# A change to a kernel

A Trainium2 kernel in Tile for eight cores. Each change is traced through the code before it is run; then its result is given, and at the end why.

## The reference

~~~python
import numpy as np
import jax
import jax.numpy as jnp
def _softmax(x, axis=-1):
    return jax.nn.softmax(x, axis=axis)
def _gelu(x):
    return jax.nn.gelu(x, approximate=True)
def _silu(x):
    return jax.nn.silu(x)
def _sigmoid(x):
    return jax.nn.sigmoid(x)
def _layernorm(x, axis=-1, eps=1e-05):
    m = jnp.mean(x, axis=axis, keepdims=True)
    v = jnp.var(x, axis=axis, keepdims=True)
    return (x - m) / jnp.sqrt(v + eps)
def _scatter_add(tgt, idx, src, axis=0):
    return tgt.at[idx].add(src)
def _segment_sum(src, seg, n):
    return jax.ops.segment_sum(src, seg, n)
kernel_name = 'mk_seq_postln_d1_jaxref_r8_7190a7'
def setup_float32(seed: int=0):
    np.random.seed(seed)
    _w = jnp.asarray
    def _L0_attn_setup():
        import jax, jax.numpy as jnp
        import numpy as np
        B, T, C, H = (2, 256, 128, 16)
        R = 32
        LORA_SCALE = 0.5
        HD = C // H
        def lora_linear(x, w, b, la, lb):
            return x @ w.T + b + LORA_SCALE * (x @ la.T @ lb.T)
        key = jax.random.key(0)
        ks = jax.random.split(key, 8)
        std = 0.02
        return {'x': jax.random.normal(ks[0], (B, T, C), jnp.float32), 'w_attn': jax.random.normal(ks[1], (3 * C, C), jnp.float32) * std, 'b_attn': jnp.zeros((3 * C,), jnp.float32), 'la_attn': jax.random.normal(ks[2], (R, C), jnp.float32) * std, 'lb_attn': jax.random.normal(ks[3], (3 * C, R), jnp.float32) * std, 'w_proj': jax.random.normal(ks[4], (C, C), jnp.float32) * std, 'b_proj': jnp.zeros((C,), jnp.float32), 'la_proj': jax.random.normal(ks[5], (R, C), jnp.float32) * std, 'lb_proj': jax.random.normal(ks[6], (C, R), jnp.float32) * std}
    _L0_attn_in = _L0_attn_setup()
    def _L0_ffn_setup():
        import jax, jax.numpy as jnp
        import numpy as np
        NUM_EXPERTS = 8
        TOP_K = 2
        B, T, D, F = (4, 256, 128, 352)
        key = jax.random.key(0)
        ks = jax.random.split(key, 5)
        return {'x': jax.random.normal(ks[0], (B, T, D), dtype=jnp.float32), 'router_w': jax.random.normal(ks[1], (D, NUM_EXPERTS), dtype=jnp.float32) * 0.02, 'gate_proj': jax.random.normal(ks[2], (NUM_EXPERTS, D, F), dtype=jnp.float32) * 0.02, 'up_proj': jax.random.normal(ks[3], (NUM_EXPERTS, D, F), dtype=jnp.float32) * 0.02, 'down_proj': jax.random.normal(ks[4], (NUM_EXPERTS, F, D), dtype=jnp.float32) * 0.02}
    _L0_ffn_in = _L0_ffn_setup()
    _d = {'L0_attn_x': _L0_attn_in['x'], 'L0_attn_w_attn': _L0_attn_in['w_attn'], 'L0_attn_b_attn': _L0_attn_in['b_attn'], 'L0_attn_la_attn': _L0_attn_in['la_attn'], 'L0_attn_lb_attn': _L0_attn_in['lb_attn'], 'L0_attn_w_proj': _L0_attn_in['w_proj'], 'L0_attn_b_proj': _L0_attn_in['b_proj'], 'L0_attn_la_proj': _L0_attn_in['la_proj'], 'L0_attn_lb_proj': _L0_attn_in['lb_proj'], 'L0_ffn_router_w': _L0_ffn_in['router_w'], 'L0_ffn_gate_proj': _L0_ffn_in['gate_proj'], 'L0_ffn_up_proj': _L0_ffn_in['up_proj'], 'L0_ffn_down_proj': _L0_ffn_in['down_proj']}
    _x0 = _d['L0_attn_x']
    _d['L0_attn_x'] = jax.random.normal(jax.random.fold_in(jax.random.key(0), 1), (4, 512, 128), dtype=_x0.dtype)
    del _x0
    return _d
def reference_float32(L0_attn_x, L0_attn_w_attn, L0_attn_b_attn, L0_attn_la_attn, L0_attn_lb_attn, L0_attn_w_proj, L0_attn_b_proj, L0_attn_la_proj, L0_attn_lb_proj, L0_ffn_router_w, L0_ffn_gate_proj, L0_ffn_up_proj, L0_ffn_down_proj):
    def _L0_attn_ref(x, w_attn, b_attn, la_attn, lb_attn, w_proj, b_proj, la_proj, lb_proj):
        import jax, jax.numpy as jnp
        import numpy as np
        B, T, C, H = (2, 256, 128, 16)
        R = 32
        LORA_SCALE = 0.5
        HD = C // H
        def lora_linear(x, w, b, la, lb):
            return x @ w.T + b + LORA_SCALE * (x @ la.T @ lb.T)
        Bsz, Tlen, Cdim = x.shape
        qkv = lora_linear(x, w_attn, b_attn, la_attn, lb_attn)
        q, k, v = jnp.split(qkv, 3, axis=2)
        rs = lambda t: t.reshape(Bsz, Tlen, H, HD).transpose(0, 2, 1, 3)
        q, k, v = (rs(q), rs(k), rs(v))
        att = jnp.einsum('bhqd,bhkd->bhqk', q, k) * (1.0 / np.sqrt(HD))
        causal = jnp.tril(jnp.ones((Tlen, Tlen), dtype=bool))
        att = jnp.where(causal[None, None], att, -jnp.inf)
        att = jax.nn.softmax(att, axis=-1)
        y = jnp.einsum('bhqk,bhkd->bhqd', att, v)
        y = y.transpose(0, 2, 1, 3).reshape(Bsz, Tlen, Cdim)
        return lora_linear(y, w_proj, b_proj, la_proj, lb_proj)
    def _L0_ffn_ref(x, router_w, gate_proj, up_proj, down_proj):
        import jax, jax.numpy as jnp
        import numpy as np
        NUM_EXPERTS = 8
        TOP_K = 2
        B, T, D, F = (4, 256, 128, 352)
        scores = jnp.einsum('btd,de->bte', x, router_w).astype(jnp.float32)
        probs = jax.nn.softmax(scores, axis=-1)
        routing_weights, routing_idx = jax.lax.top_k(probs, TOP_K)
        routing_weights = (routing_weights / jnp.sum(routing_weights, axis=-1, keepdims=True)).astype(x.dtype)
        one_hot = jax.nn.one_hot(routing_idx, NUM_EXPERTS, dtype=x.dtype)
        expert_w = jnp.einsum('btke,btk->bte', one_hot, routing_weights)
        dispatched = jnp.einsum('btd,btke->bted', x, one_hot)
        gate = jnp.einsum('bted,edf->btef', dispatched, gate_proj)
        up = jnp.einsum('bted,edf->btef', dispatched, up_proj)
        acts = jax.nn.silu(gate) * up
        expert_out = jnp.einsum('btef,efd->bted', acts, down_proj)
        return jnp.einsum('bted,bte->btd', expert_out, expert_w)
    x = L0_attn_x
    x = _layernorm(x + _L0_attn_ref(x, L0_attn_w_attn, L0_attn_b_attn, L0_attn_la_attn, L0_attn_lb_attn, L0_attn_w_proj, L0_attn_b_proj, L0_attn_la_proj, L0_attn_lb_proj), axis=-1)
    x = _layernorm(x + _L0_ffn_ref(x, L0_ffn_router_w, L0_ffn_gate_proj, L0_ffn_up_proj, L0_ffn_down_proj), axis=-1)
    return x
_drawn_inputs = setup_float32
def setup_float32(seed=0):
    import zlib
    import numpy as np
    out = dict(_drawn_inputs(seed))
    spreads = {'L0_attn_b_attn': (0.0, 0.398), 'L0_attn_b_proj': (0.0, 0.1)}
    factors = {'L0_attn_w_attn': 8.0,
     'L0_attn_la_attn': 8.0,
     'L0_attn_lb_attn': 8.0,
     'L0_attn_la_proj': 8.0,
     'L0_attn_lb_proj': 8.0,
     'L0_ffn_router_w': 8.0,
     'L0_ffn_gate_proj': 8.0,
     'L0_ffn_up_proj': 8.0,
     'L0_ffn_down_proj': 8.0}
    for name, (base, spread) in spreads.items():
        noise = np.random.default_rng([zlib.crc32(name.encode()), seed]).standard_normal(out[name].shape)
        drawn = base * np.exp(spread * noise) if base else spread * noise
        out[name] = jnp.asarray(drawn.astype(out[name].dtype))
    for name, factor in factors.items():
        out[name] = (out[name] * factor).astype(out[name].dtype)
    return out
def setup_inputs():
    return {k: jnp.asarray(v).astype(jnp.bfloat16) for k, v in setup_float32(0).items()}
def reference(**inputs):
    out = reference_float32(**{k: v.astype(jnp.float32) for k, v in inputs.items()})
    return jax.tree.map(lambda v: v.astype(jnp.bfloat16), out)
~~~

## The kernel

This version passes the check below.

~~~python
import ml_dtypes
import numpy as np
import concourse.bass as bass
import concourse.tile as tile
from concourse import mybir
from concourse.replica_groups import CCPeerInfo, PhysicalAddress, get_dma_mask_from_physical, logical_to_physical_core_id
BF = mybir.dt.bfloat16
F16 = mybir.dt.float16
F32 = mybir.dt.float32
F32R = mybir.dt.float32r
ACT = mybir.ActivationFunctionType
ALU = mybir.AluOpType
EPS = 1e-5
FALL = 8 * 352
NT = FALL // 128
def input_shard_spec():
    return {"L0_attn_x": (("core_a", "core_b"), None, None)}
def _segments(t):
    lo, hi = t * 128, t * 128 + 128
    out = []
    for e in range(lo // 352, (hi - 1) // 352 + 1):
        a, b = max(lo, e * 352), min(hi, (e + 1) * 352)
        out.append((e, a - lo, b - a))
    return out
HALF = 11
def _route(a, b):
    mask = get_dma_mask_from_physical(a.phys, b.phys)
    return CCPeerInfo(b.pnc, b.rid, mask)
def _core(arm, rank):
    return PhysicalAddress.from_phys(logical_to_physical_core_id(arm.logical - arm.logical % 8 + rank))
def _to_rank0(arm):
    return arm.logical % 8, _route(arm.pa, _core(arm, 0))
def _arrivals(arm):
    return sum(_route(_core(arm, r), arm.pa).peer_dma_mask.bit_count() for r in range(8))
SPLIT = [t for t in range(NT) if len(_segments(t)) > 1]
def kernel(tc, ins, outs):
    nc = tc.nc
    ins = {k: h[tuple(slice(None) for _ in h.shape)] for k, h in ins.items()}
    x = ins["L0_attn_x"]
    out = outs[0][:, :, :]
    ident_np = np.eye(128, dtype=ml_dtypes.bfloat16)
    r32 = np.arange(128)[:, None, None] % 32
    half = np.arange(2)[None, :, None]
    key = np.arange(128)[None, None, :]
    mrow_np = np.stack(
        [np.where(key > 2 * (32 * half + r32) + par, -1e30, 0.0) for par in range(2)], 1
    ).astype(ml_dtypes.bfloat16)
    esel_np = (key % 64 == 32 * half + r32).astype(ml_dtypes.bfloat16)
    hm_np = np.zeros((128, 10), np.float32)
    for q in range(128):
        hm_np[q, (q % 32) // 8] = 1.0 / np.sqrt(8.0)
        hm_np[q, 4 + (q % 32) // 8] = 1.0
        for vp in range(2):
            hm_np[q, 8 + vp] = -1.0 if q % 32 == 16 * (1 - vp) else 0.0
    ident_d = nc.inline_tensor(ident_np, "c_ident")
    mrow_d = nc.inline_tensor(mrow_np, "c_mrow")
    esel_d = nc.inline_tensor(esel_np, "c_esel")
    hm_d = nc.inline_tensor(hm_np, "c_hm")
    pid = nc.sync.partition_id()
    par = pid % 2
    with tc.sbuf_pool(name="sb", bufs=1) as sb, tc.psum_pool(name="ps", bufs=1) as ps, tc.manual_schedule():
        def st(name):
            return ps.tile([128, 512], F32, name=name, tag="s", bufs=6)
        ident = sb.tile([128, 128], BF, name="ident")
        wn = sb.tile([128, 4, 128], BF, name="wn")
        lbn = sb.tile([128, 4, 32], BF, name="lbn")
        la = sb.tile([32, 2, 128], BF, name="la")
        xn = sb.tile([128, 4, 128], BF, name="xn")
        xo = sb.tile([128, 2, 128], BF, name="xo")
        mrow = sb.tile([128, 2, 128], BF, name="mrow")
        esel = sb.tile([128, 2, 128], BF, name="esel")
        hm = sb.tile([128, 10], F32, name="hm")
        battn = sb.tile([1, 384], BF, name="battn")
        bproj = sb.tile([1, 128], BF, name="bproj")
        rw = sb.tile([128, 8], BF, name="rw")
        gw = sb.tile([128, FALL], BF, name="gw")
        uw = sb.tile([128, FALL], BF, name="uw")
        dw = sb.tile([128, NT, 128], BF, name="dw")
        wv_ = ins["L0_attn_w_attn"].rearrange("(t p) c -> p t c", p=128)
        xv_ = x[0].rearrange("(t p) c -> p t c", p=128)
        nc.scalar.dma_start(out=lbn[:, 0:3, :], in_=ins["L0_attn_lb_attn"].rearrange("(t p) r -> p t r", p=128))
        nc.scalar.dma_start(out=wn[:, 0:2, :], in_=wv_[:, 0:2, :])
        nc.gpsimd.dma_start(out=ident[:], in_=ident_d[:, :])
        nc.scalar.dma_start(out=xn[:, 0:2, :], in_=xv_[:, 0:2, :])
        nc.gpsimd.dma_start(out=la[:, 0, :], in_=ins["L0_attn_la_attn"])
        nc.sync.dma_start(
            out=xo[:], in_=x[0].rearrange("(t p two) c -> two p t c", p=128, two=2)[bass.ds(par, 1)].squeeze(0)
        )
        nc.gpsimd.dma_start(out=battn[:], in_=ins["L0_attn_b_attn"].unsqueeze(0))
        nc.gpsimd.dma_start(out=hm[:], in_=hm_d[:, :])
        nc.sync.dma_start(
            out=mrow[:], in_=mrow_d[:, :, :, :].rearrange("p s h c -> s p h c")[bass.ds(par, 1)].squeeze(0)
        )
        nc.gpsimd.dma_start(out=esel[:], in_=esel_d[:, :, :])
        nc.sync.dma_start(out=xn[:, 2:4, :], in_=xv_[:, 2:4, :])
        nc.sync.dma_start(out=wn[:, 2, :], in_=wv_[:, 2, :])
        nc.sync.dma_start(out=lbn[:, 3, :], in_=ins["L0_attn_lb_proj"])
        nc.sync.dma_start(out=wn[:, 3, :], in_=ins["L0_attn_w_proj"])
        nc.sync.dma_start(out=la[:, 1, :], in_=ins["L0_attn_la_proj"])
        nc.sync.dma_start(out=bproj[:], in_=ins["L0_attn_b_proj"].unsqueeze(0))
        nc.sync.dma_start(out=rw[:], in_=ins["L0_ffn_router_w"])
        nc.sync.dma_start(
            out=gw[:].rearrange("p (e f) -> p e f", e=8), in_=ins["L0_ffn_gate_proj"].rearrange("e d f -> d e f")
        )
        nc.sync.dma_start(
            out=uw[:].rearrange("p (e f) -> p e f", e=8), in_=ins["L0_ffn_up_proj"].rearrange("e d f -> d e f")
        )
        nc.sync.dma_start(
            out=dw[:], in_=ins["L0_ffn_down_proj"].rearrange("e f d -> (e f) d").rearrange("(t p) d -> p t d", p=128)
        )
        def split_down():
            for k, t in enumerate(lows):
                for h, (e, off, m) in enumerate(_segments(t)):
                    r0 = t * 128 + off - e * 352
                    nc.sync.dma_start(out=dz[off : off + m, k, h, :], in_=ins["L0_ffn_down_proj"][e, r0 : r0 + m, :])
        wu = sb.tile([128, 512], BF, name="wu")
        nc.vector.memset(wu[:], 0.0)
        onesb = sb.tile([1, 512], BF, name="onesb")
        nc.vector.memset(onesb[:], 1.0)
        ones1 = onesb[:, 0:128]
        dummy = sb.tile([128, 2], F32, name="dummy")
        nc.vector.memset(dummy[:], 0.5)
        nc.scalar.activation(out=dummy[:], in_=dummy[:], func=ACT.Exp)
        nhalf = sb.tile([128, 1], F32, name="nhalf")
        nc.vector.memset(nhalf[:], -0.5)
        zero1 = sb.tile([128, 1], F32, name="zero1")
        nc.vector.memset(zero1[:], 0.0)
        nm = sb.tile([128, 8, 2, 128], F16, name="nm")
        nc.gpsimd.memset(nm[:], 0.0)
        onesm = sb.tile([128, 4, 32], F16, name="onesm")
        nc.vector.memset(onesm[:], 0.0)
        for v in range(4):
            nc.vector.memset(onesm[:, v, 8 * v : 8 * v + 8], 1.0)
        vm = sb.tile([128, 4, 4, 128], F16, name="vm")
        nc.gpsimd.memset(vm[:], 0.0)
        uz = sb.tile([128, len(SPLIT), 2, 128], BF, name="uz")
        lows = [t for t in SPLIT if t < HALF]
        dz = sb.tile([128, len(lows), 2, 128], BF, name="dz")
        nc.gpsimd.memset(dz[:], 0.0)
        misc = ps.tile([128, 512], F32, name="misc", tag="misc", bufs=1)
        def warm(n, where=None):
            for _ in range(n):
                nc.tensor.matmul(misc[:, 384:512] if where is None else where, lhsT=wu[:, 0:128], rhs=wu[:, 0:128], start=True, stop=True)
        split_down()
        warm(23)
        ident_h = sb.tile([128, 128], F16, name="ident_h")
        ident_r = sb.tile([128, 128], F32R, name="ident_r")
        ident_2 = sb.tile([128, 128], BF, name="ident_2")
        rw_r = sb.tile([128, 8], F32R, name="rw_r")
        lbT = sb.tile([32, 512], BF, name="lbT")
        xT = sb.tile([128, 512], F32R, name="xT")
        xoT = sb.tile([128, 256], F32R, name="xoT")
        wT = sb.tile([128, 512], F32R, name="wT")
        qm = sb.tile([128, 4, 4, 64], F16, name="qm")
        kT = sb.tile([128, 512], F16, name="kT")
        def lb_t(o, t):
            nc.tensor.matmul(o, lhsT=lbn[:, t, :], rhs=ident[:], start=True, stop=True)
        def make_w(o, t):
            w_a(o, t)
            w_b(o, t)
        def w_a(o, t):
            nc.tensor.matmul(o, lhsT=wn[:, t, :], rhs=ident[:], start=True, stop=False)
        def w_b(o, t):
            nc.tensor.matmul(
                o, lhsT=la[:, 0 if t < 3 else 1, :], rhs=lbT[:, t * 128 : (t + 1) * 128], start=False, stop=True
            )
        def lora_t(t0, t1):
            o = st(f"lb{t0}")
            for t in range(t0, t1):
                lb_t(o[0:32, 128 * (t - t0) : 128 * (t - t0 + 1)], t)
            n = 128 * (t1 - t0)
            return o[0:32, 0:n], lbT[:, 128 * t0 : 128 * t0 + n]
        def x_t(src, ts, name):
            o = ps.tile([128, 2, 128], BF, name=name, tag="s", bufs=6)
            for k, t in enumerate(ts):
                nc.tensor.transpose(o[:, k, :], src[:, t, :], ident[:])
            return o
        def scores_in(name, n, col, rhs):
            o = st(name)[:, 0:n]
            nc.tensor.matmul(o, lhsT=wT[:, col : col + 128], rhs=rhs, start=True, stop=True)
            return o
        km = sb.tile([128, 4, 512], F16, name="km")
        def k_variant(v, c0, c1, eng):
            scale, bias = hm[:, 4 + v : 5 + v], hm[:, 8 + v // 2 : 9 + v // 2]
            if eng == "act":
                nc.scalar.activation(out=km[:, v, c0:c1], in_=kT[:, c0:c1], func=ACT.Identity, scale=scale, bias=bias)
            else:
                nc.gpsimd.tensor_scalar(
                    out=km[:, v, c0:c1], in0=kT[:, c0:c1], scalar1=scale, scalar2=bias, op0=ALU.mult, op1=ALU.add
                )
        def q_variant(v, qt, src, eng):
            dst = qm[:, 2 * qt : 2 * qt + 2, v, :]
            src = src.rearrange("p (b c) -> p b c", b=2)
            if eng == "dve":
                nc.vector.tensor_scalar(
                    out=dst, in0=src, scalar1=bqk[:, 0:1], scalar2=hm[:, v : v + 1], op0=ALU.add, op1=ALU.mult
                )
            else:
                nc.scalar.activation(
                    out=dst, in_=src, func=ACT.Identity, scale=hm[:, v : v + 1], bias=bq[:, v : v + 1]
                )
        bqk = sb.tile([128, 2], F32, name="bqk")
        bq = sb.tile([128, 4], F32, name="bq")
        src, dst = lora_t(0, 2)
        nc.vector.tensor_scalar(out=dst, in0=src, scalar1=0.5, scalar2=None, op0=ALU.mult)
        txa = x_t(xn, (0, 1), "txa")
        nc.scalar.copy(out=xT[:, 0:256], in_=txa[:])
        twk = ps.tile([128, 128], F32, name="twk", tag="acc0", bufs=1)[:]
        twq = st("twq")[:, 0:128]
        w_a(twk, 1)
        w_a(twq, 0)
        txo = x_t(xo, (0,), "txo")
        w_b(twk, 1)
        w_b(twq, 0)
        tb = st("tb")
        for k in range(2):
            nc.tensor.matmul(
                tb[:, k : k + 1], lhsT=battn[:, 128 * k : 128 * k + 128], rhs=onesb[:, 0:1], start=True, stop=True
            )
        nc.vector.tensor_copy(out=xoT[:, 0:128], in_=txo[:, 0, :])
        nc.scalar.copy(out=wT[:, 128:256], in_=twk)
        nc.vector.tensor_copy(out=wT[:, 0:128], in_=twq)
        nc.vector.tensor_copy(out=bqk[:], in_=tb[:, 0:2])
        nc.vector.tensor_scalar(out=bq[:], in0=hm[:, 0:4], scalar1=bqk[:, 0:1], scalar2=None, op0=ALU.mult)
        warm(6)
        tq = scores_in("tq0", 128, 0, xoT[:, 0:128])
        tk = scores_in("tk0", 256, 128, xT[:, 0:256])
        q_variant(0, 0, tq, "dve")
        nc.scalar.activation(out=kT[:, 0:256], in_=tk, func=ACT.Identity, bias=bqk[:, 1:2], scale=1.0)
        q_variant(1, 0, tq, "dve")
        q_variant(2, 0, tq, "act")
        q_variant(3, 0, tq, "act")
        nc.vector.tensor_copy(out=ident_h[:], in_=ident[:])
        tv = None
        def split_up():
            for k, t in enumerate(SPLIT):
                for h, (e, off, m) in enumerate(_segments(t)):
                    nc.gpsimd.tensor_copy(out=uz[:, k, h, off : off + m], in_=uw[:, t * 128 + off : t * 128 + off + m])
        def make_v():
            nonlocal tv
            tv = ps.tile([128, 512], F32, name="tv", tag="acc0", bufs=1)
            nc.tensor.matmul(
                tv[:].rearrange("p (j c) -> p j c", j=4), lhsT=ones1,
                rhs=battn[:, 256:384].unsqueeze(1).to_broadcast([1, 4, 128]), start=True, stop=False,
            )
            for j in range(4):
                nc.tensor.matmul(
                    tv[:, j * 128 : (j + 1) * 128], lhsT=xT[:, j * 128 : (j + 1) * 128], rhs=wT[:, 256:384],
                    start=False, stop=(j == 3),
                )
        def copy_v(v):
            src = tv[:].rearrange("p (j i w d) -> p j i w d", j=4, i=4, w=4)[:, :, :, v, :]
            dst = vm[:, :, v, :].rearrange("p j (i w d) -> p j i w d", i=4, w=4)[:, :, :, v, :]
            nc.scalar.copy(out=dst, in_=src)
        units = [(0, 0, 0), (0, 1, 0), (0, 0, 1), (0, 1, 1), (1, 0, 1), (1, 0, 0), (1, 1, 0), (1, 1, 1)]
        ptt, mtt = {}, {}
        seen = set()
        def nat_mm(tiles, off, b, vp, ip):
            n = 128 * (b + 1)
            def score(i2):
                i = 2 * ip + i2
                r = slice(32 * i, 32 * i + 32)
                nc.tensor.matmul(
                    tiles[i2][:, off : off + n],
                    lhsT=qm[r, b, 2 * vp : 2 * vp + 2, :].rearrange("p v c -> p (v c)"), rhs=kT[r, 0:n],
                    start=(off == 0), stop=False, tile_position=(32 * i, 0),
                )
            def cut(i2, h):
                i = 2 * ip + i2
                r = slice(32 * i, 32 * i + 32)
                nc.tensor.matmul(
                    tiles[i2][:, off + n - 128 : off + n], lhsT=esel[r, h, :], rhs=mrow[r, h, :],
                    start=False, stop=(h == 1 and b > 0), tile_position=(32 * i, 0),
                )
            return [(n, lambda i2=i2: score(i2)) for i2 in range(2)] + [
                (128, lambda i2=i2, h=h: cut(i2, h)) for h in range(2) for i2 in range(2)
            ]
        def nat_max(tiles, off, b, u):
            qt, vp, ip = units[u]
            n = 128 * (b + 1)
            for i2 in range(2):
                col = 32 * (2 * ip + i2) + 16 * (1 - vp)
                nc.vector.tensor_reduce(
                    out=nm[:, u, b % 2, col : col + 1], in_=tiles[i2][:, off : off + n], op=ALU.max,
                    axis=mybir.AxisListType.X,
                )
        def two(name):
            return [st(f"{name}_{i2}") for i2 in range(2)]
        def nat_parts(u):
            if u >= 8:
                return []
            qt, vp, ip = units[u]
            def both():
                t = two(f"n{u}")
                return [t] + nat_mm(t, 0, 0, vp, ip) + nat_mm(t, 128, 1, vp, ip), lambda: (
                    nat_max(t, 0, 0, u), nat_max(t, 128, 1, u)
                )
            def one(b):
                t = two(f"n{u}_{b}")
                return [t] + nat_mm(t, 0, b, vp, ip), lambda: nat_max(t, 0, b, u)
            return [both] if qt == 0 else [lambda: one(2), lambda: one(3)]
        def stage_x(u):
            if u >= 8:
                return
            qt, vp, ip = units[u]
            mp = misc[:, 0:256].rearrange("p (b c) -> p b c", b=2)
            nc.tensor.matmul(
                mp, lhsT=ident_h[:], rhs=qm[:, 2 * qt : 2 * qt + 2, 2 * vp : 2 * vp + 2, :].rearrange("p b v c -> p b (v c)"),
                start=True, stop=False,
            )
            for b in range(2):
                nc.tensor.matmul(mp[:, b, :], lhsT=nm[:, u, b, :], rhs=ident_h[:], start=False, stop=(b == 1))
            qa = sb.tile([128, 2, 128], F16, name=f"qa{u}", tag="qa", bufs=4)
            nc.scalar.copy(out=qa[:], in_=mp)
            mtt[u] = qa
        def head_blocks(qt):
            if qt == 0:
                return [(0, 0, 128, 0), (1, 128, 64, 1)]
            return [(0, 0, 128, 0), (1, 128, 128, 0), (2, 256, 128, 0), (3, 384, 64, 1)]
        def score_mm(tiles, base, u, v, first, final):
            qt, vp, ip = units[u]
            mT = mtt[u]
            blocks = head_blocks(qt)
            a = 64 * (v % 2)
            ops = []
            def mm(i2, out_, lhsT, rhs, start, stop):
                nc.tensor.matmul(
                    out_, lhsT=lhsT, rhs=rhs, start=start, stop=stop, tile_position=(32 * (2 * ip + i2), 0)
                )
            def rows(i2):
                return slice(32 * (2 * ip + i2), 32 * (2 * ip + i2) + 32)
            for j, c0, n, b0 in blocks:
                for i2 in range(2):
                    ops.append((n, lambda i2=i2, j=j, c0=c0, n=n, b0=b0: mm(
                        i2, tiles[i2][:, base + c0 : base + c0 + n].rearrange("p (b c) -> p b c", c=64),
                        km[rows(i2), v, 128 * j : 128 * j + 128], mT[rows(i2), b0:2, a : a + 64],
                        first and j == 0, False,
                    )))
                if j >= 2 * qt:
                    for h in range(2):
                        for i2 in range(2):
                            ops.append((32, lambda i2=i2, j=j, c0=c0, h=h: mm(
                                i2, tiles[i2][:, base + c0 + 32 * h : base + c0 + 32 * h + 32],
                                mrow[rows(i2), h, :], ident[rows(i2), rows(i2)],
                                False, final and h == 1 and j == blocks[-1][0],
                            )))
            return ops
        def score_parts(u):
            qt, vp, ip = units[u]
            def both():
                t = two(f"s{u}")
                def fin():
                    pT = []
                    for i2 in range(2):
                        p_ = sb.tile([128, 448], F16, name=f"pT{u}_{i2}", tag="pT", bufs=20)
                        nc.scalar.activation(out=p_[:, 0:384], in_=t[i2][:, 0:384], func=ACT.Exp)
                        pT.append(p_)
                    ptt[u] = [(pT, 0), (pT, 192)]
                return [t] + score_mm(t, 0, u, 2 * vp, True, False) + score_mm(t, 192, u, 2 * vp + 1, False, True), fin
            def one(part):
                t = two(f"s{u}_{part}")
                def fin():
                    pT = []
                    for i2 in range(2):
                        p_ = sb.tile([128, 448], F16, name=f"pT{u}_{part}_{i2}", tag="pT", bufs=20)
                        nc.scalar.activation(out=p_[:], in_=t[i2][:, 0:448], func=ACT.Exp)
                        pT.append(p_)
                    ptt.setdefault(u, []).append((pT, 0))
                return [t] + score_mm(t, 0, u, 2 * vp + part, True, True), fin
            return [both] if qt == 0 else [lambda: one(0), lambda: one(1)]
        def emit(*makers, fill=0):
            made = [m() for m in makers if m is not None]
            lists = [ops[1:] for ops, _ in made]
            if fill:
                for _ in range(fill):
                    nc.tensor.matmul(made[-1][0][0][0][:], lhsT=wu[:, 0:128], rhs=wu[:], start=True, stop=True)
            pairs = []
            for ops in lists:
                at = 0
                for n in range(0, len(ops), 2):
                    pairs.append((at, ops[n : n + 2]))
                    at += ops[n][0] + 32
            pairs.sort(key=lambda p: p[0])
            for _, pair in pairs:
                for _, f in pair:
                    f()
            for _, fin in made:
                fin()
        def stage_p(ua, ub, part):
            qt, vp, _ = units[ua]
            v = 2 * vp + part
            for j, c0, n, b0 in head_blocks(qt):
                for w in range(2):
                    for u in (ua, ub):
                        ip = units[u][2]
                        pT, base = ptt[u][part]
                        for i2 in range(2):
                            i = 2 * ip + i2
                            first = (qt, i) not in seen
                            seen.add((qt, i))
                            last = v == 3 and j == 1 + 2 * qt
                            nc.tensor.matmul(
                                acc[32 * i : 32 * i + 32, qt, w, 64 * b0 : 128],
                                lhsT=vm[:, j, v, 32 * i : 32 * i + 32] if w == 0 else onesm[:, v, :],
                                rhs=pT[i2][:, base + c0 : base + c0 + n], start=first, stop=last and w == 1,
                                tile_position=(0, 32 * i),
                            )
        rec = sb.tile([128, 2, 128], F32, name="rec")
        yT = sb.tile([128, 2, 128], F32R, name="yT")
        def normalize(qt):
            nc.vector.reciprocal(out=rec[:, qt, :], in_=acc[:, qt, 1, :])
            nc.vector.tensor_tensor(out=yT[:, qt, :], in0=acc[:, qt, 0, :], in1=rec[:, qt, :], op=ALU.mult)
        x1 = sb.tile([128, 2, 128], F32R, name="x1")
        x1T = sb.tile([128, 2, 128], BF, name="x1T")
        x1Tr = sb.tile([128, 2, 128], F32R, name="x1Tr")
        xe = sb.tile([128, 2, 8, 128], BF, name="xe")
        small = {}
        def sm(name, shape, dt=F32):
            return sb.tile(shape, dt, name=name)
        def ln_stats(zp, nm_):
            st6 = sm(f"st6{nm_}", [128, 6])
            mv = sm(f"mv{nm_}", [128, 2])
            rs = sm(f"rs{nm_}", [128, 1])
            ve = sm(f"ve{nm_}", [128, 1])
            nc.vector.bn_stats(out=st6[:], in_=zp)
            nc.vector.bn_aggr(out=mv[:], in_=st6[:])
            nc.vector.tensor_scalar(out=ve[:], in0=mv[:, 1:2], scalar1=EPS, scalar2=None, op0=ALU.add)
            nc.gpsimd.tensor_tensor(out=rs[:], in0=ve[:], in1=nhalf[:], op=ALU.pow)
            return zp, mv, rs
        def ln_apply(o, zp, mv, rs):
            nc.vector.tensor_scalar(
                out=o, in0=zp, scalar1=mv[:, 0:1], scalar2=rs[:], op0=ALU.subtract, op1=ALU.mult
            )
        def side(name, shape, qt, dt=F32):
            return st(f"{name}{qt}")[:, 0 : shape[1]]
        stats, tts, rts, wbcs, mks = {}, {}, {}, {}, {}
        def proj(q):
            proj_a(q)
            proj_b(q)
        def proj_a(q):
            z = side("z", [128, 128], q) if q == 0 else misc[:, 0:128]
            nc.tensor.matmul(z[:], lhsT=xoT[:, q * 128 : (q + 1) * 128], rhs=ident_r[:], start=True, stop=False)
            nc.tensor.matmul(z[:], lhsT=ones1, rhs=bproj[:], start=False, stop=False)
            stats[q] = z
        def proj_b(q):
            nc.tensor.matmul(stats[q], lhsT=yT[:, q, :], rhs=wT[:, 384:512], start=False, stop=True)
        def ln1_a(q):
            stats[q] = ln_stats(stats[q], f"a{q}")
        def ln1_b(q):
            ln_apply(x1[:, q, :], *stats[q])
        def x1t_mm(q):
            tts[q] = side("t4", [128, 128], q) if q == 0 else misc[:, 128:256]
            nc.tensor.matmul(tts[q], lhsT=x1[:, q, :], rhs=ident_r[:], start=True, stop=True)
        def x1t_copy(q):
            if q == 0:
                nc.vector.tensor_copy(out=x1Tr[:, q, :], in_=tts[q])
                nc.scalar.copy(out=x1T[:, q, :], in_=tts[q])
            else:
                nc.scalar.copy(out=x1T[:, q, :], in_=tts[q])
                nc.vector.tensor_copy(out=x1Tr[:, q, :], in_=tts[q])
        def do_proj(q):
            proj(q)
            ln1_a(q)
            ln1_b(q)
        def do_x1t(q):
            x1t_mm(q)
            x1t_copy(q)
        def router_mm(q):
            rts[q] = side("rt", [128, 8], q) if q == 0 else misc[:, 256:264]
            nc.tensor.matmul(rts[q], lhsT=x1Tr[:, q, :], rhs=rw_r[:], start=True, stop=True)
        def do_router(q):
            router_mm(q)
            router(q)
        def router(q):
            rt = rts[q]
            top = sm(f"top{q}", [128, 8])
            nb = sm(f"nb{q}", [128, 1])
            th = sm(f"th{q}", [128, 8])
            mk = sm(f"mk{q}", [128, 8])
            wt = sm(f"wt{q}", [128, 8], BF)
            nc.vector.max(out=top[:], in_=rt[:])
            if q == 1:
                nc.vector.tensor_scalar(
                    out=nb[:], in0=top[:, 0:1], scalar1=top[:, 1:2], scalar2=-0.5, op0=ALU.add, op1=ALU.mult
                )
                nc.vector.tensor_scalar(out=mk[:], in0=rt[:], scalar1=top[:, 1:2], scalar2=2.0, op0=ALU.is_ge, op1=ALU.mult)
                nc.scalar.activation(out=th[:], in_=rt[:], func=ACT.Tanh, bias=nb[:], scale=1.0)
                mks[q] = (th, mk)
            else:
                me = sm("me", [128, 8])
                se = sm("se", [128, 1])
                nc.vector.tensor_scalar(out=nb[:], in0=top[:, 0:1], scalar1=-1.0, scalar2=None, op0=ALU.mult)
                nc.vector.tensor_scalar(out=mk[:], in0=rt[:], scalar1=top[:, 1:2], scalar2=4.0, op0=ALU.is_ge, op1=ALU.mult)
                nc.scalar.activation(out=th[:], in_=rt[:], func=ACT.Exp, bias=nb[:], scale=1.0)
                nc.vector.tensor_tensor(out=me[:], in0=th[:], in1=mk[:], op=ALU.mult)
                nc.vector.reduce_sum(out=se[:], in_=me[:], axis=mybir.AxisListType.X)
                nc.vector.reciprocal(out=se[:], in_=se[:])
                nc.vector.tensor_scalar(out=wt[:], in0=me[:], scalar1=se[:], scalar2=4.0, op0=ALU.mult, op1=ALU.mult)
            small[q] = wt
        def router_end(q):
            th, mk = mks[q]
            nc.vector.scalar_tensor_tensor(
                out=small[q][:], in0=th[:], scalar=1.0, in1=mk[:], op0=ALU.add, op1=ALU.mult
            )
        def wbc_mm(q):
            wt = small[q]
            wbc = [
                st(f"wbc{q}_{h}")[:].rearrange("p (e c) -> p e c", e=4) if q == 0 or h == 1 else None for h in range(2)
            ]
            for e in range(0 if q == 0 else 4, 8):
                nc.tensor.matmul(
                    wbc[e // 4][:, e % 4, :], lhsT=wt[:, e : e + 1].to_broadcast([128, 128]), rhs=ident_2[:], start=True, stop=True
                )
            wbcs[q] = wbc
        def xe_mult(q, halves=(0, 1)):
            wbc = wbcs[q]
            for h in halves:
                nc.vector.tensor_tensor(
                    out=xe[:, q, 4 * h : 4 * h + 4, :], in0=wbc[h],
                    in1=x1T[:, q, :].unsqueeze(1).to_broadcast([128, 4, 128]), op=ALU.mult,
                )
        groups = [
            [list(range(g, min(g + 4, NT))) for g in range(0, NT, 4)],
            [list(range(a, min(a + 4, b))) for a0, b in ((0, HALF), (HALF, NT)) for a in range(a0, b, 4)],
        ]
        def gate(q, ts):
            g = st(f"ga{q}_{ts[0]}")
            for k, t in enumerate(ts):
                nc.tensor.matmul(
                    g[:, k * 128 : (k + 1) * 128], lhsT=gw[:, t * 128 : (t + 1) * 128], rhs=x1T[:, q, :],
                    start=True, stop=True,
                )
            n = 128 * len(ts)
            sg = sb.tile([128, 512], BF, name="sg", tag="sg", bufs=6)
            nc.scalar.activation(out=sg[:, 0:n], in_=g[:, 0:n], func=ACT.Silu)
            return sg
        def up(q, ts):
            o = st(f"up{q}_{ts[0]}")
            for k, t in enumerate(ts):
                segs = _segments(t)
                if q == 1 and t < HALF:
                    nc.tensor.matmul(
                        o[:, k * 128 : (k + 1) * 128], lhsT=uw[:, t * 128 : (t + 1) * 128], rhs=x1T[:, q, :],
                        start=True, stop=True,
                    )
                    continue
                for h, (e, off, m) in enumerate(segs):
                    w = uw[:, t * 128 : (t + 1) * 128] if len(segs) == 1 else uz[:, SPLIT.index(t), h, :]
                    nc.tensor.matmul(
                        o[:, k * 128 : (k + 1) * 128], lhsT=w, rhs=xe[:, q, e, :], start=(h == 0),
                        stop=(h == len(segs) - 1),
                    )
            return o
        def mult(q, ts, o, sg, pool=False):
            n = 128 * len(ts)
            ac = sb.tile([128, 512], BF, name="ac", tag="ac", bufs=6)
            if pool:
                uc = sb.tile([128, 512], BF, name="uc", tag="uc", bufs=2)
                nc.scalar.copy(out=uc[:, 0:n], in_=o[:, 0:n])
                nc.gpsimd.tensor_tensor(out=ac[:, 0:n], in0=uc[:, 0:n], in1=sg[:, 0:n], op=ALU.mult)
                return ac
            nc.vector.tensor_tensor(out=ac[:, 0:n], in0=o[:, 0:n], in1=sg[:, 0:n], op=ALU.mult)
            return ac
        left = {(0, False): NT, (1, True): HALF, (1, False): NT - HALF}
        def down(q, ts, ac):
            grp = (q, q == 1 and ts[0] < HALF)
            left[grp] -= len(ts)
            for k, t in enumerate(ts):
                end = left[grp] == 0 and k == len(ts) - 1
                if q == 1 and t < HALF:
                    segs = _segments(t)
                    for h, (e, off, m) in enumerate(segs):
                        nc.tensor.matmul(
                            dlow[:, e, :], lhsT=ac[:, k * 128 : (k + 1) * 128],
                            rhs=dw[:, t, :] if len(segs) == 1 else dz[:, lows.index(t), h, :],
                            start=(left[grp] + len(ts) == HALF and k == 0 and h == 0), stop=end and h == len(segs) - 1,
                        )
                    continue
                nc.tensor.matmul(
                    d_ps[q], lhsT=ac[:, k * 128 : (k + 1) * 128], rhs=dw[:, t, :],
                    start=False, stop=end,
                )
        def residual(q):
            nc.tensor.matmul(d_ps[q], lhsT=x1T[:, q, :], rhs=ident[:], start=True, stop=False)
        dsc = sb.tile([128, 4, 128], BF, name="dsc")
        def weigh_low():
            nc.vector.tensor_tensor(
                out=dsc[:], in0=dlow[:], in1=small[1][:, 0:4].unsqueeze(2).to_broadcast([128, 4, 128]), op=ALU.mult
            )
        def add_low():
            for e in range(4):
                nc.tensor.matmul(d_ps[1], lhsT=ident_2[:], rhs=dsc[:, e, :], start=False, stop=False)
        mine = sb.tile([128, 2, 128], BF, name="mine")
        every = [sb.tile([128, 8, 128], BF, name=f"every{q}") for q in range(2)]
        for q in range(2):
            nc.gpsimd.memset(every[q][:], 0.0)
        ov = out.rearrange("b (q p s) d -> q p b (s d)", q=2, s=2)
        def ln2_a(q):
            stats[q] = ln_stats(d_ps[q], f"b{q}")
        def finish_tile(q):
            zp, mv, rs = stats[q]
            if q == 0:
                mr = sm("mr", [128, 1])
                nc.gpsimd.tensor_tensor(out=mr[:], in0=mv[:, 0:1], in1=rs[:], op=ALU.mult)
                nc.gpsimd.tensor_tensor(out=mr[:], in0=zero1[:], in1=mr[:], op=ALU.subtract)
                nc.scalar.activation(out=mine[:, q, :], in_=zp, func=ACT.Identity, bias=mr[:], scale=rs[:])
            else:
                ln_apply(mine[:, q, :], zp, mv, rs)
            for arm in tc.SwitchCoreId([mybir.EngineType.Pool], n=128):
                rank, to = _to_rank0(arm)
                cc.remote_dma(
                    every[q][:, rank, :], mine[:, q, :], remote_sem=cc.sems[q], pid=to.peer_pid,
                    routing_id=to.peer_routing_id, dma_engine_mask=to.peer_dma_mask,
                )
                if rank == 0:
                    cc.wait_inc(cc.sems[q], _arrivals(arm), acquire=[every[q][:]])
            src = every[q][:].rearrange("p (b s) d -> p b (s d)", s=2)
            nc.sync.dma_start(out=ov[q][:, 0:2, :], in_=src[:, 0:2, :])
            (nc.sync if q == 0 else nc.scalar).dma_start(out=ov[q][:, 2:4, :], in_=src[:, 2:4, :])
        warm(8)
        emit(nat_parts(0)[0])
        txb = ps.tile([128, 3, 128], BF, name="txb", tag="s", bufs=6)
        for k in range(2):
            nc.tensor.transpose(txb[:, k, :], xn[:, 2 + k, :], ident[:])
        nc.tensor.transpose(txb[:, 2, :], xo[:, 1, :], ident[:])
        nc.scalar.copy(out=xT[:, 256:512], in_=txb[:, 0:2, :])
        nc.scalar.copy(out=xoT[:, 128:256], in_=txb[:, 2, :])
        lb2 = ps.tile([128, 256], F32, name="lb2", tag="acc0", bufs=1)
        for t in (2, 3):
            lb_t(lb2[0:32, 128 * (t - 2) : 128 * (t - 1)], t)
        emit(nat_parts(1)[0])
        tq1 = scores_in("tq1", 128, 0, xoT[:, 128:256])
        for v in (2, 3):
            k_variant(v, 0, 256, "pool")
        k_variant(0, 0, 256, "act")
        k_variant(1, 0, 256, "act")
        nc.scalar.mul(out=lbT[:, 256:512], in_=lb2[0:32, :], mul=0.5)
        warm(3)
        stage_x(0)
        emit(nat_parts(2)[0])
        tk1 = scores_in("tk1", 256, 128, xT[:, 256:512])
        nc.scalar.activation(out=kT[:, 256:512], in_=tk1, func=ACT.Identity, bias=bqk[:, 1:2], scale=1.0)
        q_variant(0, 1, tq1, "act")
        q_variant(1, 1, tq1, "act")
        for v in range(4):
            k_variant(v, 256, 512, "pool")
        wvp = ps.tile([128, 256], F32, name="wvp", tag="acc0", bufs=1)
        for t in (2, 3):
            make_w(wvp[:, 128 * (t - 2) : 128 * (t - 1)], t)
        def late_a():
            q_variant(2, 1, tq1, "act")
            q_variant(3, 1, tq1, "act")
            nc.scalar.copy(out=wT[:, 256:512], in_=wvp[:])
        nc.vector.tensor_copy(out=ident_r[:], in_=ident[:])
        nc.vector.tensor_scalar(out=ident_2[:], in0=ident[:], scalar1=0.25, scalar2=None, op0=ALU.mult)
        nc.vector.tensor_copy(out=rw_r[:], in_=rw[:])
        def new_acc():
            nonlocal acc
            acc = ps.tile([128, 2, 2, 128], F32, name="acc", tag="acc0", bufs=1)
        acc = None
        steps = [
            ((3, 0), (0, 0), 0, [lambda: stage_x(1), late_a]),
            ((4, 0), (1, 0), 1, [lambda: stage_x(2)]),
            ((4, 1), None, 1, [make_v, lambda: [copy_v(v) for v in range(4)], new_acc, lambda: stage_x(3)]),
            ((5, 0), (2, 0), 0, [lambda: nc.gpsimd.memset(uz[:], 0.0), split_up]),
            ((5, 1), (3, 0), 1, [lambda: stage_x(4), lambda: stage_p(0, 2, 0), lambda: stage_p(0, 2, 1)]),
            ((6, 0), (4, 0), 1, [lambda: stage_p(1, 3, 0)]),
            ((6, 1), (4, 1), 1, [lambda: stage_x(5), lambda: stage_p(1, 3, 1), lambda: normalize(0)]),
            ((7, 0), (5, 0), 1, [lambda: stage_x(6), lambda: proj(0), lambda: ln1_a(0)]),
            ((7, 1), (5, 1), 1, [lambda: ln1_b(0)]),
            (None, (6, 0), 1, [lambda: stage_p(4, 5, 0), lambda: stage_x(7), lambda: x1t_mm(0), lambda: x1t_copy(0)]),
            (None, (6, 1), 1, [lambda: stage_p(4, 5, 1), lambda: do_router(0)]),
            (None, (7, 0), 1, []),
            (None, (7, 1), 2, []),
        ]
        for nk, sk, fill, then in steps:
            emit(nat_parts(nk[0])[nk[1]] if nk else None, score_parts(sk[0])[sk[1]] if sk else None, fill=fill)
            for f in then:
                f()
        d_ps = [None, None]
        work = [(q, ts) for q in range(2) for ts in groups[q]]
        sgs, ups, acs = {}, {}, {}
        def ga(n):
            sgs[n] = gate(*work[n])
        def um(n):
            ups[n] = up(*work[n])
        def mu(n, pool=False):
            acs[n] = mult(*work[n], ups[n], sgs[n], pool)
        def mu_half(n, h):
            if h == 0:
                acs[n] = sb.tile([128, 512], BF, name="ac", tag="ac", bufs=6)
            c = slice(256 * h, 256 * h + 256)
            nc.vector.tensor_tensor(out=acs[n][:, c], in0=ups[n][:, c], in1=sgs[n][:, c], op=ALU.mult)
        def dn(n):
            down(*work[n], acs[n])
        wbc_mm(0)
        xe_mult(0)
        with tc.collective(
            replica_groups=[list(range(8))], shared_outs=[every[0][:], every[1][:]], sems=2
        ) as cc:
            stage_p(6, 7, 0)
            stage_p(6, 7, 1)
            ga(0)
            ga(1)
            proj_a(1)
            um(0)
            normalize(1)
            mu_half(0, 0)
            um(1)
            proj_b(1)
            ln1_a(1)
            mu(1, True)
            mu_half(0, 1)
            ga(2)
            ga(3)
            d_ps[0] = ps.tile([128, 128], F32, name="dps0", tag="acc0", bufs=1)[:]
            residual(0)
            um(3)
            mu(3, True)
            um(2)
            ga(4)
            ln1_b(1)
            dn(0)
            x1t_mm(1)
            mu(2)
            x1t_copy(1)
            ga(5)
            um(5)
            um(4)
            mu(4, True)
            mu(5)
            ga(6)
            router_mm(1)
            router(1)
            um(6)
            dn(1)
            router_end(1)
            ga(7)
            um(7)
            mu(7, True)
            dlow = misc[:].rearrange("p (e c) -> p e c", e=4)
            dn(2)
            wbc_mm(1)
            mu(6)
            xe_mult(1, (1,))
            ga(8)
            um(8)
            dn(5)
            ga(9)
            um(9)
            mu(8)
            ga(10)
            dn(3)
            dn(4)
            ln2_a(0)
            um(10)
            mu(9)
            dn(6)
            finish_tile(0)
            ga(11)
            dn(7)
            um(11)
            dn(8)
            mu(10)
            weigh_low()
            d_ps[1] = st("dps1")[:, 0:128]
            residual(1)
            mu(11)
            dn(9)
            dn(10)
            add_low()
            dn(11)
            ln2_a(1)
            finish_tile(1)
~~~

## The check

Each version is built for the chip and then run in the instruction-level simulator with its race detector on. The run must end, and the outputs must be finite and agree with the reference within bounds. A version can fail by a data race, a semaphore race, a deadlock, NaN or inf, wrong values, a read of memory that it has not written, or a refusal by the build. The simulator fills memory that was never written with NaN and refuses most reads of bytes that still belong to an earlier tile. Tile gives a tile its slot at its first write; tiles of one tag take their slots in the order in which the code first writes them, while other ready work may be reordered; a deadlock over slots is found when the kernel is built.

## Change 1, to the kernel above

~~~diff
--- before.py
+++ after.py
@@ -30,8 +30,8 @@
     return PhysicalAddress.from_phys(logical_to_physical_core_id(arm.logical - arm.logical % 8 + rank))
 def _to_rank0(arm):
     return arm.logical % 8, _route(arm.pa, _core(arm, 0))
-def _arrivals(arm):
-    return sum(_route(_core(arm, r), arm.pa).peer_dma_mask.bit_count() for r in range(8))
+def _arrivals(arm, ranks):
+    return sum(_route(_core(arm, r), arm.pa).peer_dma_mask.bit_count() for r in ranks)
 SPLIT = [t for t in range(NT) if len(_segments(t)) > 1]
 def kernel(tc, ins, outs):
     nc = tc.nc
@@ -609,11 +609,15 @@
             for arm in tc.SwitchCoreId([mybir.EngineType.Pool], n=128):
                 rank, to = _to_rank0(arm)
                 cc.remote_dma(
-                    every[q][:, rank, :], mine[:, q, :], remote_sem=cc.sems[q], pid=to.peer_pid,
+                    every[q][:, rank, :], mine[:, q, :], remote_sem=cc.sems[2 * q + rank // 4], pid=to.peer_pid,
                     routing_id=to.peer_routing_id, dma_engine_mask=to.peer_dma_mask,
                 )
                 if rank == 0:
-                    cc.wait_inc(cc.sems[q], _arrivals(arm), acquire=[every[q][:]])
+                    for h in range(2):
+                        cc.wait_inc(
+                            cc.sems[2 * q + h], _arrivals(arm, range(4 * h, 4 * h + 4)),
+                            acquire=[every[q][:, 4 * h : 4 * h + 4, :]],
+                        )
             src = every[q][:].rearrange("p (b s) d -> p b (s d)", s=2)
             nc.sync.dma_start(out=ov[q][:, 0:2, :], in_=src[:, 0:2, :])
             (nc.sync if q == 0 else nc.scalar).dma_start(out=ov[q][:, 2:4, :], in_=src[:, 2:4, :])
@@ -696,7 +700,7 @@
         wbc_mm(0)
         xe_mult(0)
         with tc.collective(
-            replica_groups=[list(range(8))], shared_outs=[every[0][:], every[1][:]], sems=2
+            replica_groups=[list(range(8))], shared_outs=[every[0][:], every[1][:]], sems=4
         ) as cc:
             stage_p(6, 7, 0)
             stage_p(6, 7, 1)
~~~

### Trace

1. The diff, hunk by hunk.
   - `_arrivals(arm, ranks)` gains a second argument; the sum runs over `ranks` instead of `range(8)`. No buffer is touched.
   - In `finish_tile`, `remote_sem` becomes `cc.sems[2 * q + rank // 4]`. Destination `every[q][:, rank, :]` and source `mine[:, q, :]` are as before.
   - In the same function, the one `wait_inc` on rank 0 becomes two, on `cc.sems[2 * q + h]`, each acquiring `every[q][:, 4 * h : 4 * h + 4, :]`.
   - `tc.collective(... sems=4)` replaces `sems=2`.
   - Pools, tags, PSUM banks and tile shapes do not change.

2. Signature. Does another caller still pass one argument? `_arrivals` is called only in `finish_tile`, and that line now passes `range(4 * h, 4 * h + 4)`. A fresh range is built for each call, so no iterator is exhausted between arms. `rank` comes from `arm.logical % 8`, a Python integer, so `rank // 4` is 0 or 1 at build time.

3. Semaphore indices. The calls are `finish_tile(0)` and `finish_tile(1)`.
   - q=0, ranks 0 to 3: index 0. Ranks 4 to 7: index 1.
   - q=1, ranks 0 to 3: index 2. Ranks 4 to 7: index 3.
   
   The highest index is 3, and `sems=4` gives 0 to 3. Two more semaphores are small against the 256 on the core that the Trainium skill's overview states, of which some are reserved. The waits use 2q+0 and 2q+1, the same four values, so each semaphore that a sender raises has its waiter on rank 0.

4. Counts. Can a wait ask for more than arrives, or less? A sender of rank r uses `to = _route(arm.pa, _core(arm, 0))` and passes `to.peer_dma_mask`. The receiver sums `_route(_core(arm, r), arm.pa).peer_dma_mask.bit_count()` in an arm whose rank is 0, where `arm.pa` stands for the same core as `_core(arm, 0)`. The two route calls therefore have the same pair of arguments for each r.
   - Let b0 to b7 be the bit counts. Formerly the wait on `sems[0]` was b0+...+b7.
   - Now `sems[0]` is awaited for b0+b1+b2+b3 and receives those four contributions.
   - `sems[1]` is awaited for b4+b5+b6+b7 and receives those four.
   
   The old total splits without remainder. Rank 0 sends to itself as well; b0 is in the first sum and its transfer uses index 0.

5. Can a different set of increments meet a wait early? The Trainium skill's DMA page warns that transfers sharing a semaphore can fill an intermediate count with each other's engine completions, and that only the full value means the data has landed. Here the threshold for `sems[0]` equals the total of everything ever sent to it: four transfers, one per rank, one call for q=0. Reaching the total needs all four to be complete. A slow rank 2 cannot be replaced by rank 5, because rank 5 raises index 1. Nor can q=1 traffic stand in for q=0, since it raises indices 2 and 3. No semaphore is used a second time by this kernel, so nothing clears one between uses in the printed lines.

6. Acquired bytes. Tile `every[q]` is [128, 8, 128] BF, so each rank owns 256 bytes per partition.
   - h=0 acquires ranks 0 to 3, bytes 0 to 1023; these are exactly the bytes whose writers raise index 2q.
   - h=1 acquires ranks 4 to 7, bytes 1024 to 2047, whose writers raise 2q+1.
   
   Middle trip: rank 3 writes bytes 768 to 1023 and raises 2q+0; 3 // 4 is 0, inside the first slice. Rank 4 writes 1024 to 1279 and raises 2q+1. The boundary falls in the same place for data and semaphore.

7. Readers. `src` is `"p (b s) d -> p b (s d)"` with s=2, so b runs 0 to 3 and b covers ranks 2b and 2b+1. The first store reads `src[:, 0:2, :]`, ranks 0 to 3; the second reads `src[:, 2:4, :]`, ranks 4 to 7. Could the second store run after only the first wait? Its bytes are named by the acquire of h=1, so its dependency is that second wait; the first store's bytes belong to h=0. Neither store crosses the halves. Together the two acquires cover the old `every[q][:]` in full, so no byte loses its acquire.

8. Early remote writes. May a peer's data land before the local `nc.gpsimd.memset(every[q][:], 0.0)`? Both tiles remain in `shared_outs`, and the memsets precede the `tc.collective` block in the code. The change leaves that entry alone, and the remote destinations are the same slices. On ranks 1 to 7 the stores read the memset zeros, with no incoming data and no wait, unchanged by the split.

9. Hang. The two waits sit one after the other on Pool in a rank-0 arm, after that arm's own `remote_dma`. Could waiting on h=0 first withhold something that h=1 needs? Ranks 4 to 7 send from their own `mine` and never wait on rank 0's progress past the shared buffers' readiness. Rank 0 itself contributes only to h=0, and its send is issued before either wait. With arrivals in the order 4 to 7 and then 0 to 3, the first wait holds until its half lands and the second is then already satisfied. Rank 0 blocks Pool until all eight have arrived, as one total count did. Pool's later work on rank 0, such as the power in `ln2_a(1)`, stands behind both waits, and no peer needs that work before its own q=0 send.

10. Operands and neighbours. The `acquire` slice is a step-one run inside a partition. The added instruction is a wait on Pool; it touches no PSUM and starts no compute. Whether `wait_inc` restricts two uses in one arm is not in the printed lines, though the semaphores and acquired slices are distinct.

11. Weighing. The riskiest new access is the store of `src[:, 2:4, :]`, which now depends on the second wait alone; `acquire=[every[q][:, 4 * h : 4 * h + 4, :]]` with h=1 names exactly its bytes, and `rank // 4` sends exactly its writers to that semaphore. Counts, indices and slices agree, and the arithmetic of the outputs is untouched. The forecast is a pass, with a small reserve for unseen builder rules on the waits.

Verdict before the run: it passes the check (chance of passing: 91 in 100).

### Result

The version passed the check.

## Why change 1 passed

A near version gave wrong values:

~~~text
AssertionError: relative error 8.660295e-01 > 2e-2
assert 0.86602954246583 < 0.02
~~~

From that version to this one:

~~~diff
--- before.py
+++ after.py
@@ -31,6 +31,6 @@
 def _to_rank0(arm):
     return arm.logical % 8, _route(arm.pa, _core(arm, 0))
-def _arrivals(arm):
-    return sum(_route(_core(arm, r), arm.pa).peer_dma_mask.bit_count() for r in range(8))
+def _arrivals(arm, ranks):
+    return sum(_route(_core(arm, r), arm.pa).peer_dma_mask.bit_count() for r in ranks)
 SPLIT = [t for t in range(NT) if len(_segments(t)) > 1]
 def kernel(tc, ins, outs):
@@ -610,9 +610,13 @@
                 rank, to = _to_rank0(arm)
                 cc.remote_dma(
-                    every[q][0:32, rank, :], mine[0:32, q, :], remote_sem=cc.sems[q], pid=to.peer_pid,
+                    every[q][:, rank, :], mine[:, q, :], remote_sem=cc.sems[2 * q + rank // 4], pid=to.peer_pid,
                     routing_id=to.peer_routing_id, dma_engine_mask=to.peer_dma_mask,
                 )
                 if rank == 0:
-                    cc.wait_inc(cc.sems[q], _arrivals(arm), acquire=[every[q][:]])
+                    for h in range(2):
+                        cc.wait_inc(
+                            cc.sems[2 * q + h], _arrivals(arm, range(4 * h, 4 * h + 4)),
+                            acquire=[every[q][:, 4 * h : 4 * h + 4, :]],
+                        )
             src = every[q][:].rearrange("p (b s) d -> p b (s d)", s=2)
             nc.sync.dma_start(out=ov[q][:, 0:2, :], in_=src[:, 0:2, :])
@@ -697,5 +701,5 @@
         xe_mult(0)
         with tc.collective(
-            replica_groups=[list(range(8))], shared_outs=[every[0][:], every[1][:]], sems=2
+            replica_groups=[list(range(8))], shared_outs=[every[0][:], every[1][:]], sems=4
         ) as cc:
             stage_p(6, 7, 0)
~~~

The send is where this could most easily break. Rank 0's two stores of `src` read all 128 partitions, and rows no peer writes hold the zeros of `nc.gpsimd.memset(every[q][:], 0.0)`. The line `every[q][:, rank, :], mine[:, q, :]` sends every row.

The near version sent `every[q][0:32, rank, :], mine[0:32, q, :]`, so 96 of 128 partitions stayed zero. Output rows are layer-normalised and so nearly equal in norm; losing three quarters of them gives sqrt(96/128) = 0.8660, and the message reads 0.8660. That run ended with finite values: its awaited total comes from `peer_dma_mask.bit_count()`, which does not depend on how many rows are sent, so a count cannot reveal a short send.

The split of the counts also holds. Ranks 0 to 3 raise `cc.sems[2 * q]` and ranks 4 to 7 `cc.sems[2 * q + 1]`; `_arrivals(arm, range(4 * h, 4 * h + 4))` announces exactly those senders, and `acquire=[every[q][:, 4 * h : 4 * h + 4, :]]` names exactly their slots. The Trainium skill's DMA page says only the full count means the data has landed, and each announced count is its semaphore's whole total. The deciding rule is in the code: the rows sent must cover the rows stored. Chip behaviour was not run.

The trace in hindsight. The forecast was right. Steps 4 to 7 decided it: senders, totals, slots and stored ranks agree.

Step 9 is false in "The two waits sit one after the other on Pool", in "the first wait holds until its half lands", in "Rank 0 blocks Pool until all eight have arrived" and in "stands behind both waits": here `cc.wait_inc`, without `block_collective=True`, executes nothing; later accesses to the acquired slices wait. Step 10 is false in "The added instruction is a wait on Pool": it is a declaration. Step 8 is false in "no wait" for ranks 1 to 7: stores after the join wait for the largest arm count, to which the join pads the other arms.

Step 10's open doubt, two declarations in one arm, is settled by the passing build. The trace took the full-partition send as unchanged in step 1 and did not test its row coverage.

To carry over. When remote sends and their announced counts are regrouped, check that the partitions and slots written cover every byte later stored, and that each announced count sums exactly the senders of its acquired slice; a count from DMA masks does not show how many rows were sent.
